# A change to a kernel

A Trainium2 kernel in raw Bass. Each change is traced through the code before it is run; then its result is given, and at the end why.

## The inputs

From the reference program:

~~~python
kernel_name = 'mk_gnn_preln_d4_gnn_r8_9b9afd'
~~~

The reference program's inputs, by name, type and shape:

~~~text
x: float32 [1250, 512]
src: int32 [20000]
dst: int32 [20000]
L0_gnn_W_l: float32 [512, 512]
L0_gnn_b_l: float32 [512]
L0_gnn_W_r: float32 [512, 512]
L0_gnn_gamma: float32 [512]
L0_gnn_beta: float32 [512]
L1_gnn_norm1_g: float32 [512]
L1_gnn_norm1_b: float32 [512]
L1_gnn_norm2_g: float32 [512]
L1_gnn_norm2_b: float32 [512]
L1_gnn_W_conv: float32 [512, 512]
L1_gnn_b_conv: float32 [512]
L1_gnn_Wq: float32 [512, 512]
L1_gnn_Wk: float32 [512, 512]
L1_gnn_Wv: float32 [512, 512]
L1_gnn_Wo: float32 [512, 512]
L1_gnn_proj: float32 [256, 64]
L2_gnn_Ws: float32 [8, 512, 64]
L2_gnn_Wb: float32 [8, 64]
L2_gnn_a_w: float32 [8, 128]
L2_gnn_a_b: float32 [8]
L3_gnn_W: float32 [512, 1536]
~~~

## The kernel

This version passes the check below. Parts that the changes do not touch are left out, as marked.

~~~python
from contextlib import ExitStack
import concourse.bass as bass
from concourse import mybir
ALU = mybir.AluOpType
ACT = mybir.ActivationFunctionType
AX = mybir.AxisListType.X
F32, BF16, F16 = mybir.dt.float32, mybir.dt.bfloat16, mybir.dt.float16
I32, I16 = mybir.dt.int32, mybir.dt.int16
RMAX = bass.bass_isa.ReduceOp.max
N, E, D = 1250, 20000, 512
TILES, ROWS = 10, 125
KD = D // 128
CHUNK = 125
CHUNKS = 4
GROUPS = E // (CHUNKS * CHUNK)
H, DH = 8, 64
VA = DH + 1
NPERF, MPERF = 256, 256
PB = NPERF // 128
# ... lines 20 to 25 left out
HEAD_HALF = 5
LEAD = 16
# ... lines 28 to 34 left out
QUAD = 4
BARRED = 2.0 ** 100
HINT = 2.0 ** -25
FLOOR = -18.0
# ... lines 39 to 44 left out
def block_at(ps, rows, t):
    at = 512 * (t // 4) + ROWS * (t % 4)
# ... lines 47 to 51 left out
def gnn_program(nc, a, out, layers=4):
    ctx = ExitStack()
    with ctx:
# ... lines 55 to 62 left out
        cntT = sb("cntT", [128, TILES, N], I16)
# ... lines 64 to 76 left out
        hint_c = sb("hint_c", [128, 1])
        barred_c = sb("barred_c", [128, 1])
# ... lines 79 to 92 left out
        scl1 = sb("scl1", [128, KD])
        shf1 = sb("shf1", [128, KD])
# ... lines 95 to 114 left out
        fold = sb("fold", [128, DH])
# ... lines 116 to 121 left out
        AW = 31808
        arena = sb("arena", [128, AW])
        def region(off, shape, dt=F32):
            n = 1
            for s in shape:
                n *= s
            words = (n * SIZE[dt] + 3) // 4
            assert off + words <= AW, (off, words)
            v = arena[:, off:off + words]
            if dt != F32:
                v = v.bitcast(dt)
            if len(shape) == 2:
                v = v.rearrange("p (a b) -> p a b", a=shape[0])
            if len(shape) == 3:
                v = v.rearrange("p (a b c) -> p a b c", a=shape[0], b=shape[1])
            if len(shape) == 4:
                v = v.rearrange("p (a b c d) -> p a b c d", a=shape[0], b=shape[1], c=shape[2])
            return v
        h_nm = region(0, [TILES, D])
        hT = region(6250, [KD, N])
        rdeg_b = region(11250, [N])
        pos_b = region(12500, [N])
        h_pair = [region(2560 * i, [TILES, D], F16) for i in range(2)]
        G = 13750
# ... lines 146 to 149 left out
        iota_h = region(G + 3900, [N], F16)
# ... lines 151 to 161 left out
        aggT = region(G, [KD, N])
        yT = region(G + 5000, [KD, N])
# ... lines 164 to 166 left out
        cntT_16 = [region(G + 14750 + 625 * i, [N], F16) for i in range(2)]
        oT = region(G + 16800, [KD, NPERF])
# ... lines 169 to 172 left out
        attnT = region(G + 1024, [KD, NPERF])
        sq = region(G + 4096, [2, KD * NPERF])
        kf = region(G + 4096, [H, PB * MPERF])
        qkT = region(G + 8192, [2, KD * NPERF])
        qfT = region(G + 10300, [H, PB * NPERF])
        v_perf = region(G + 16800, [PB, H, VA])
# ... lines 179 to 197 stand in the diff
        hT3 = region(5120, [KD, N])
        w_k, w_q, w_v = [region(10120 + 2048 * i, [KD, D]) for i in range(3)]
# ... lines 200 to 209 stand in the diff
        psS = [small[:, 0:512], small[:, 512:1024]]
        def shift_ps(h):
            return psW[1][0:3 * TILES, 1024:1024 + ROWS] if h == 0 else small[0:3 * TILES, 384:384 + ROWS]
        turned_a = psW[1][0:ROWS, 0:1024].rearrange("p (b c) -> p b c", b=2)[:, :, 0:4 * ROWS].rearrange("p b (c i) -> p b c i", i=ROWS)
# ... lines 214 to 219 left out
        def acc_view(ps):
            return ps[0:ROWS, 0:1024].rearrange("p (u c) -> p u c", u=2)[:, :, 0:HEAD_HALF * VA].rearrange(
                "p u (t d) -> p u t d", d=VA)
        names = """ident_set w_gat_in sel_set x_in edges_in vec_in w_in wv_in wo_in edges_f32 edges_turned
# ... lines 224 to 226 left out
            x_plus_h h1_made h_split cT_wide cT_used lo_wide lo_made lo_used agg_full agg_read w_turned
# ... lines 228 to 230 left out
            atT_out o_full o_out conv_full conv_out wx_full wx_out wa_made c_full
            c_out rows_full rows_out rows_kept cols_turned cols_out gat_w_in ln_made none_made hi_made lo_made2 bb0_in bb1_in
            tb0_in tb1_in max2_made shift_made shift_turned shift_row shift_kept shift_lo_in shift_hi_in masked2
            relu2_made z2_made exp2_made used2 acc2_full acc2_out turned2 ones_set acc_read proj3_full proj3_1 proj3_out v3_full v3_hi v3_out
            stack0_set stack1_set w_maxed w_spread fit_set log_set score3_full score3_read max3_made exp3_made turned3a turned3b
            hi3a hi3b lo3a lo3b pv3_full o3_out folded3 waits_taken var_ready root_out dve_done stored phase_done pool_done""".split()
        S = {n: sem(n) for n in names}
# ... lines 238 to 248 left out
        def after(eng, signal, count):
            if not isinstance(count, int) or count > 0:
                eng.wait_ge(S[signal], count)
        def split_cols(eng, done, dst, rest, src):
            part = [dst[:, i, :] if len(dst.shape) == 3 else dst[:, :, i, :] for i in range(3)]
            done(eng.tensor_copy(part[0], src))
            done(eng.tensor_tensor(rest, src, part[0], ALU.subtract))
            done(eng.tensor_copy(part[1], rest))
            return eng.tensor_tensor(part[2], rest, part[1], ALU.subtract)
# ... lines 258 to 260 left out
        def _(sp):
# ... lines 262 to 273 left out
            for r in range(2):
                sp.dma_start(proj_nat[:, :, DH * r:DH * r + DH],
# ... lines 276 to 279 left out
            sp.dma_start(w_b, a["L1_gnn_Wk"].rearrange(rows, p=128)).then_inc(S["w_in"], 16)
            sp.dma_start(wv, a["L1_gnn_Wv"].rearrange(rows, p=128)).then_inc(S["wv_in"], 16)
            sp.dma_start(wo, a["L1_gnn_Wo"].rearrange(rows, p=128)).then_inc(S["wo_in"], 16)
            phase_end(sp, 3)
# ... lines 284 to 290 stand in the diff
            phase_end(sp, 4)
            def sources_in(h):
                sp.dma_start(b_bc[h % 2], rows_kept[H + h, :].partition_broadcast(128)).then_inc(S[f"bb{h % 2}_in"], 16)
            def targets_in(h):
                sp.dma_start(t_bc[h % 2], rows_kept[h, :].partition_broadcast(128)).then_inc(S[f"tb{h % 2}_in"], 16)
            def shift_in(h, signal, lo, hi):
                parts3 = shift_kept[h, :].rearrange("(r i) -> r i", r=3)
                sp.dma_start(ln_hi[ROWS:128, lo:hi, :], parts3.unsqueeze(1).to_broadcast([3, hi - lo, N])).then_inc(S[signal], 16)
# ... lines 299 to 309 stand in the diff
                sp.wait_ge(S["shift_kept"], 16 * (h + 1))
                if h >= 1:
                    sp.wait_ge(S["masked2"], TILES * (h - 1) + HEAD_HALF)
                shift_in(h, "shift_lo_in", 0, HEAD_HALF)
                if 1 <= h < H - 1:
                    sp.wait_ge(S["relu2_made"], TILES * h)
                    targets_in(h + 1)
                if h + 2 < H:
                    sp.wait_ge(S["max2_made"], TILES * (h + 1))
                    sources_in(h + 2)
                if h >= 1:
                    sp.wait_ge(S["masked2"], TILES * h)
                shift_in(h, "shift_hi_in", HEAD_HALF, TILES)
# ... lines 323 to 327 left out
            def stack(h):
                g, b, own = h // 2, h % 2, slice(DH * (h % 2), DH * (h % 2) + DH)
                for dst, src in ((q_both[b][0:DH, :], q_hi), (q_both[b][DH:128, :], q_lo), (k_both[b][0:DH, :], k_hi),
                                 (k_both[b][DH:128, :], k_hi), (k_rest[b][0:DH, :], k_lo)):
                    sp.dma_start(dst, src[own, g, :]).then_inc(S[f"stack{b}_set"], 16)
# ... lines 333 to 342 left out
            for n, part in ((18, slice(0, D - DH)), (20, slice(D - DH, D))):
                sp.wait_ge(S["acc_read"], H + n)
                sp.dma_start(rows_out[:, :, part], x_nm[0:ROWS, :, part]).then_inc(S["stored"], 16)
# ... lines 346 to 348 left out
        def _(pool):
# ... lines 350 to 354 left out
            pool.memset(bar_c[:, :], BARRED).then_inc(S["bars_set"], 1)
# ... lines 356 to 381 left out
            for t in range(TILES):
                pool.wait_ge(S["h_made"], t + 1)
                pool.tensor_tensor(x_nm[0:ROWS, t, :], x_nm[0:ROWS, t, :], h32[t % RING][0:ROWS, :], ALU.add).then_inc(S["x_plus_h"], 1)
# ... lines 385 to 390 left out
            pool.memset(v_gat[0:ROWS, :, :, DH], 1.0).then_inc(S["ones_set"], 1)
# ... lines 392 to 407 left out
        def _(act):
            def copy(dst, src, **k):
                return act.activation(dst, src, ACT.Copy, **k)
            for n in range(2 * KD):
                act.wait_ge(S["w_turned"], n + 1)
                w = (w_a, w_b)[n // KD]
                copy(w[:, n % KD, :], psW[n % 2][:, 512 * (n // 2 % 3):512 * (n // 2 % 3) + 512]).then_inc(S["w_turn_read"], 1)
            def turned_counts(t, r):
# ... lines 416 to 419 left out
                copy(cntT[0:ROWS, lo:hi, t * ROWS:(t + 1) * ROWS], src).then_inc(S["counts_turn_read"], 1)
            for t in range(TILES):
# ... lines 422 to 426 left out
                copy(cnt_f[t % 3][0:ROWS, :], psW[t % 2][0:ROWS, 0:N], accum_out=deg_col[0:ROWS, t:t + 1]).then_inc(S["counts_f32"], 1)
                if t == 0:
                    act.wait_ge(S["bars_set"], 1)
                act.activation(mask[0:ROWS, t, :], psW[t % 2][0:ROWS, 0:N], ACT.Relu, bias=bar_c[0:ROWS, :], scale=-BARRED).then_inc(S["mask_made"], 1)
# ... lines 431 to 436 left out
            copy(row_sb[:, :], psS[1][0:3 * TILES, 0:ROWS]).then_inc(S["deg_row_out"], 1)
# ... lines 438 to 442 left out
            def scale_y(func):
                for half in range(2):
                    nodes = slice(half * HEAD_HALF * ROWS, (half + 1) * HEAD_HALF * ROWS)
                    for f in range(KD):
                        act.activation(yT[:, f, nodes], yT[:, f, nodes], func, bias=shf[:, f:f + 1],
                                       scale=scl[:, f:f + 1]).then_inc(S["y_scaled"], 1)
# ... lines 449 to 451 left out
            def relu_norm(l):
                take_root(ROWS, TILES)
                act.wait_ge(S["ln_ready"], l + 1)
                for t in range(TILES):
# ... lines 456 to 461 left out
                    act.activation(dst, x_nm[0:ROWS, t, :], ACT.Relu, bias=nbias[0:ROWS, t:t + 1],
                                   scale=rstd[0:ROWS, t:t + 1]).then_inc(S["h_made"], 1)
# ... lines 464 to 467 left out
            def widen(l, big):
                for half in range(2):
                    for j in range(TILES):
# ... lines 471 to 473 left out
                        elif n >= TILES:
                            act.wait_ge(S["agg_full"], 2 * l + half)
                        copy(cntT_16[j % 2][0:ROWS, :], cntT[0:ROWS, j, :]).then_inc(S["cT_wide"], 1)
                    with act.If(big > 0):
                        for j in range(TILES):
                            n = TILES * (2 * l + half) + j
                            if j >= 2:
                                act.wait_ge(S["lo_used"], n - 1)
# ... lines 482 to 487 stand in the diff
            widen(0, big)
            act.wait_ge(S["vec_in"], 16 * 10)
            act.wait_ge(S["x_plus_h"], TILES)
            for f in range(KD):
                act.wait_ge(S["y_full"], f + 1)
                act.activation(yT[:, f, :], psW[f % 2][:, 0:N], ACT.Identity, bias=bl_c[:, f:f + 1]).then_inc(S["y_out"], 1)
# ... lines 494 to 497 left out
            if layers >= 2:
                relu_norm(1)
                take_root(128, KD)
                for r in range(2):
                    act.wait_ge(S["qk_full"], r + 1)
                    act.mul(qkT[:, r, :], psW[r][:, 0:KD * NPERF], DH ** -0.25).then_inc(S["qk_out"], 1)
                act.wait_ge(S["proj_turned"], 1)
                copy(projT[:, :], psW[1][:, 1024:1024 + MPERF]).then_inc(S["proj_out"], 1)
                act.wait_ge(S["kbias_set"], 1)
                for h in range(H):
                    for b in range(PB):
                        e = act.activation(kf[:, h, MPERF * b:MPERF * b + MPERF], head_bank(h)[:, MPERF * b:MPERF * b + MPERF],
                                           ACT.Exp, bias=kbias[:, h, b:b + 1])
                    e.then_inc(S["kf_exp"], 1)
                for h in range(H):
                    act.wait_ge(S["uq_max"], h + 1)
                    for b in range(PB):
                        e = act.activation(qf[:, h, MPERF * b:MPERF * b + MPERF], head_bank(h)[:, MPERF * b:MPERF * b + MPERF],
                                           ACT.Exp, bias=qbias[:, h, b:b + 1])
                    e.then_inc(S["qf_exp"], 1)
                for h in range(H):
                    act.wait_ge(S["qf_turned"], h + 1)
                    copy(qfT[:, h, :], psS[h % 2][:, :]).then_inc(S["qfT_out"], 1)
                act.wait_ge(S["at_turned"], 1)
                copy(attnT.rearrange("p k n -> p (k n)"), psW[0][:, 0:KD * NPERF]).then_inc(S["atT_out"], 1)
                act.wait_ge(S["o_full"], 1)
# ... lines 524 to 547 stand in the diff
                    copy(w_row[:, :], shift_ps(h)).then_inc(S["shift_row"], 1)
                def positive_part(n):
                    h, t = divmod(n, TILES)
                    act.wait_ge(S[f"tb{h % 2}_in"], 16 * (h // 2 + 1))
                    after(act, "used2", n - RINGS + 1)
                    act.activation(ring[n % RINGS][0:ROWS, :], t_bc[h % 2][0:ROWS, :], ACT.Relu, scale=0.8,
                                   bias=b08[0:ROWS, h, t:t + 1]).then_inc(S["relu2_made"], 1)
                def acc_out(h):
                    after(act, "turned2", h)
# ... lines 557 to 571 stand in the diff
                positive_part(0)
                positive_part(1)
                for n in range(H * TILES):
                    h, t = divmod(n, TILES)
# ... lines 576 to 579 left out
                    act.activation(row, row, ACT.Exp, bias=b02[0:ROWS, h, t:t + 1]).then_inc(S["exp2_made"], 1)
# ... lines 581 to 586 left out
            if layers >= 4:
                relu_norm(3)
                for t in range(TILES):
# ... lines 590 to 592 left out
                    act.activation(v_pair[0:ROWS, t, :, 0, :], psS[t % 2][0:ROWS, :].rearrange("p (h d) -> p h d", h=H), ACT.Copy,
                                   scale=fit[0:ROWS, 0:1]).then_inc(S["v3_hi"], 1)
                for n in range(2 * KD):
                    act.wait_ge(S["proj3_full"], n + 1)
                    act.activation((k_hi, q_hi)[n // KD][:, n % KD, :], psW[n % 2][:, 0:N], ACT.Copy,
                                   scale=fit[:, 1 + n // KD:2 + n // KD]).then_inc(S["proj3_1"], 1)
                def upper(n):
                    pair, s = n // 2, n % 2
                    dst = turned[pair % 2][0:ROWS, :, s, :]
                    act.wait_ge(S["turned3a"], n + 1)
                    if s == 0:
                        after(act, "pv3_full", pair - 1)
                    act.mul(dst[:, 0:8, :].rearrange("p (b c) i -> p b c i", b=2), turned_a, UP).then_inc(S["hi3a"], 1)
                    act.wait_ge(S["turned3b"], n + 1)
                    act.mul(dst[:, 8:10, :], turned_b, UP).then_inc(S["hi3b"], 1)
                for n in range(H * TILES + 5):
                    if n >= 6 and n % 2 == 0:
# ... lines 610 to 616 stand in the diff
                        act.wait_ge(S["max3_made"], n + 1)
                        row = row3[n % ROWS3][0:ROWS, :]
                        act.activation(row, row, ACT.Exp, bias=neg_max[0:ROWS, n % TILES:n % TILES + 1], scale=unit[0:ROWS, 0:1],
                                       accum_out=den3[0:ROWS, n:n + 1]).then_inc(S["exp3_made"], 1)
            phase_end(act, 6)
        @block.vector
        def _(dve):
            done = Order(dve, S["dve_done"])
            tt, ts, stt = dve.tensor_tensor, dve.tensor_scalar, dve.scalar_tensor_tensor
# ... lines 626 to 647 left out
            done(ts(tile_hi, tile_lo, float(ROWS), None, ALU.add))
            done(tt(flag[0], largest, tile_lo.unsqueeze(2).to_broadcast(shape), ALU.is_ge))
            done(tt(flag[1], smallest, tile_hi.unsqueeze(2).to_broadcast(shape), ALU.is_lt))
            done(tt(flag[0], flag[0], flag[1], ALU.mult))
            done(tt(flag[1], flag[0], up, ALU.mult))
            done(dve.tensor_reduce(hi, flag[1], AX, ALU.max))
            done(tt(flag[1], flag[0], down, ALU.mult))
# ... lines 655 to 688 left out
            def rsqrt(dst, var):
                rows, cols = dst.shape
                ts(var_eps[0:rows, 0:cols], var, EPS, None, ALU.add).then_inc(S["var_ready"], 1)
# ... lines 692 to 694 left out
            def ln_stats(l):
# ... lines 696 to 702 left out
                stt(nbias[0:ROWS, :], mv[0:ROWS, :, 0], -1.0, rstd[0:ROWS, :], ALU.mult, ALU.mult).then_inc(S["ln_ready"], 1)
                for t in range(TILES):
                    dve.wait_ge(S["h_turned"], TILES * l + t + 1)
                    dve.tensor_copy((hT if l < 3 else hT3)[:, :, t * ROWS:(t + 1) * ROWS], psS[t % 2][:, 0:KD * ROWS].rearrange("p (k c) -> p k c", k=KD)).then_inc(S["hT_made"], 1)
                    if l < 2:
                        dve.wait_ge(S["h1_made"], TILES * l + t + 1)
                        stt(h_pair[1][0:ROWS, t, :], h32[t % RING][0:ROWS, :], HS, h_pair[0][0:ROWS, t, :], ALU.mult, ALU.subtract).then_inc(S["h_split"], 1)
            def low_counts(l, half, big):
                with dve.If(big > 0):
                    for j in range(TILES):
                        dve.wait_ge(S["lo_wide"], TILES * (2 * l + half) + j + 1)
                        tt(cntT_16[j % 2][0:ROWS, :], cntT[0:ROWS, j, :], cntT_16[j % 2][0:ROWS, :], ALU.subtract).then_inc(S["lo_made"], 1)
            def bn_over_nodes(src, ready, gamma, beta, s_out, b_out):
# ... lines 716 to 720 left out
                for f in range(KD):
                    s = dve.bn_aggr(bnv[:, f, :], bns[:, f, :, :].rearrange("p c s -> p (c s)"))
                done(s)
                rsqrt(s_out[:, :], bnv[:, :, 1])
# ... lines 725 to 730 stand in the diff
                    tt(x_nm[0:ROWS, t, :], x_nm[0:ROWS, t, :], psS[t % 2][0:ROWS, :], ALU.add).then_inc(S["x_updated"], 1)
                    if t >= 1:
                        dve.wait_ge(S["x_updated"], base + t)
                        x_stats(t - 1)
                dve.wait_ge(S["x_updated"], base + TILES)
            def sums(h, signal, steps):
                dve.wait_ge(S[signal], steps)
                acc = acc_view(small)
                rd = rden[0:ROWS, :]
                rd2 = rd.rearrange("p (u t) -> p u t", u=2)
                done(ts(rd2, acc[:, :, :, DH], TINY, None, ALU.max))
                done(dve.reciprocal(rd, rd))
                done(tt(head_sum[0:ROWS, :, :, :], acc[:, :, :, 0:DH], rd2.unsqueeze(3).to_broadcast([ROWS, 2, HEAD_HALF, DH]), ALU.mult))
                xs = x_nm[0:ROWS, :, :].rearrange("p t (h d) -> p t h d", h=H)[:, :, h, :]
                tt(xs, xs, head_sum[0:ROWS, :, :, :].rearrange("p u t d -> p (u t) d"), ALU.add).then_inc(S["acc_read"], 1)
# ... lines 746 to 748 left out
            done(blocks_out(dve.tensor_copy, pos_b, psW[0], 128))
            done(dve.tensor_reduce(bnd[:, 0, 0:1], pos_b[0:1, :], AX, ALU.max))
            done(ts(bnd[:, 0, 0:1], bnd[:, 0, 0:1], EXACT16, None, ALU.is_gt))
            done(dve.tensor_copy(bounds_i[:, 3 * TILES:3 * TILES + 1], bnd[:, 0, 0:1]))
            phase_end(dve, 1)
            big = has_big_count(dve)
            ln_stats(0)
            done(ts(rdeg_b, pos_b, 1.0, None, ALU.max))
            done(dve.reciprocal(rdeg_b, rdeg_b))
            done(ts(rdeg_b, rdeg_b, 1.0 / HS, None, ALU.mult))
            done(ts(pos_b, pos_b, 1.0, None, ALU.min))
            for k in range(KD):
                if k % 2 == 0:
                    low_counts(0, k // 2, big)
                    dve.wait_ge(S["agg_full"], k // 2 + 1)
                tt(aggT[:, k, :], psW[k % 2][:, 0:N], rdeg_b, ALU.mult).then_inc(S["agg_read"], 1)
            dve.wait_ge(S["vec_in"], 16 * 10)
            bn_over_nodes(yT, lambda f: dve.wait_ge(S["y_out"], f + 1), ga0_c, be0_c, scl, shf).then_inc(S["y_stats"], 1)
# ... lines 767 to 769 left out
            if layers >= 2:
                ln_stats(1)
                bn_over_nodes(hT, lambda f: dve.wait_ge(S["hT_made"], TILES * 2), g1_c, b1_c, scl1, shf1).then_inc(S["bn1_ready"], 1)
                done(dve.memset(v_perf[:, :, :, DH:VA], 1.0))
                dve.wait_ge(S["v_full"], 1)
                for b in range(PB):
                    c = dve.tensor_copy(v_perf[:, b, :, 0:DH], psS[b][:, :].rearrange("p (h d) -> p h d", h=H))
                c.then_inc(S["v_out"], 1)
                dve.wait_ge(S["qk_out"], 2)
                tt(sq, qkT, qkT, ALU.mult).then_inc(S["sq_made"], 1)
# ... lines 780 to 789 left out
                stt(kbias[:, :, :], kdiag[:, :, :], -1.0, kmaxa[:, :].unsqueeze(2).to_broadcast([128, H, PB]),
                    ALU.mult, ALU.subtract).then_inc(S["kbias_set"], 1)
                for h in range(H):
                    dve.wait_ge(S["kf_exp"], h + 1)
                    ts(kf[:, h, :], kf[:, h, :], MPERF ** -0.5, KEPS, ALU.mult, ALU.add).then_inc(S["kf_made"], 1)
                for h in range(H):
                    dve.wait_ge(S["uq_full"], h + 1)
                    done(dve.tensor_reduce(qmax[:, h, :], head_bank(h).rearrange("p (b m) -> p b m", b=PB), AX, ALU.max))
                    stt(qbias[:, h, :], qdiag[:, h, :], -1.0, qmax[:, h, :], ALU.mult, ALU.subtract).then_inc(S["uq_max"], 1)
                for h in range(H):
                    dve.wait_ge(S["qf_exp"], h + 1)
                    ts(qf[:, h, :], qf[:, h, :], MPERF ** -0.5, KEPS, ALU.mult, ALU.add).then_inc(S["qf_made"], 1)
                for h in range(H):
                    dve.wait_ge(S["kv_full"], h + 1)
                    dve.tensor_copy(kv_perf[:, h, :, :], psW[h % 2][:, 0:PB * VA].rearrange("p (b d) -> p b d", b=PB)).then_inc(S["kv_out"], 1)
                for h in range(H):
                    dve.wait_ge(S["at_full"], h + 1)
                    at = psW[h % 2][:, 512:512 + PB * VA].rearrange("p (b d) -> p b d", b=PB)
                    done(ts(pz[:, h, :], at[:, :, DH], KEPS, None, ALU.add))
                    done(dve.reciprocal(pz[:, h, :], pz[:, h, :]))
# ... lines 810 to 824 stand in the diff
                        done(tt(prod, w_gat[:, k, :, :], half, ALU.mult))
# ... lines 826 to 856 stand in the diff
                       ALU.add).then_inc(S["wx_out"], 1)
                def largest_source(q):
                    h, i = divmod(q, TILES)
                    if i == 0:
                        dve.wait_ge(S[f"bb{h % 2}_in"], 16 * (h // 2 + 1))
                        after(dve, "shift_made", h - 1)
                    after(dve, "max2_made", q)
                    take_wait()
# ... lines 865 to 886 stand in the diff
                    dve.wait_ge(S["relu2_made"], n + 1)
                    tt(row, psW[0][0:ROWS, 0:N], row, ALU.add).then_inc(S["z2_made"], 1)
                    if n + LEAD < H * TILES:
                        largest_source(n + LEAD)
                    if n % TILES == 4 and n >= TILES:
                        sums(n // TILES - 1, "turned2", n // TILES)
                    if n >= H * TILES - TILES:
# ... lines 894 to 899 stand in the diff
            phase_end(dve, 5)
            if layers >= 4:
                ln_stats(3)
# ... lines 903 to 907 left out
                done(ts(w_all[:, :], w_all[:, :], float(D), LEAST, ALU.mult, ALU.max))
                done(dve.reciprocal(fit[:, :], w_all[:, :]))
                ts(fit[:, :], fit[:, :], TOP16, None, ALU.mult).then_inc(S["fit_set"], 1)
                dve.wait_ge(S["fit_set"], 1)
                done(tt(unit[:, 3:4], fit[:, 1:2], fit[:, 2:3], ALU.mult))
                done(ts(unit[:, 1:2], unit[:, 3:4], DH ** 0.5, None, ALU.mult))
                done(dve.reciprocal(unit[:, 0:1], unit[:, 1:2]))
                done(ts(unit[:, 2:3], unit[:, 0:1], -1.0, None, ALU.mult))
                done(ts(unit[:, 3:4], fit[:, 0:1], UP, None, ALU.mult))
                def scaled_logs(t):
                    dve.wait_ge(S["log_set"], t + 1)
                    return ts(log_tile(t)[0:ROWS, :], log_tile(t)[0:ROWS, :], unit[0:ROWS, 1:2], LOWEST, ALU.mult, ALU.max)
                for t in range(TILES):
                    dve.wait_ge(S["v3_hi"], t + 1)
                    stt(v_pair[0:ROWS, t, :, 1, :], psS[t % 2][0:ROWS, :].rearrange("p (h d) -> p h d", h=H), fit[0:ROWS, 0:1],
                        v_pair[0:ROWS, t, :, 0, :], ALU.mult, ALU.subtract).then_inc(S["v3_out"], 1)
                    scaled_logs(t).then_inc(S["log_set"], 1)
                for n in range(2 * KD):
                    hi, lo = ((k_hi, k_lo), (q_hi, q_lo))[n // KD]
                    dve.wait_ge(S["proj3_1"], n + 1)
                    stt(lo[:, n % KD, :], psW[n % 2][:, 0:N], fit[:, 1 + n // KD:2 + n // KD], hi[:, n % KD, :],
                        ALU.mult, ALU.subtract).then_inc(S["proj3_out"], 1)
                def lower(n):
                    dst = turned[n // 2 % 2][0:ROWS, :, :, :]
# ... lines 932 to 934 left out
                    stt(wide(2 + s), turned_a, UP, wide(s), ALU.mult, ALU.subtract).then_inc(S["lo3a"], 1)
                    dve.wait_ge(S["hi3b"], n + 1)
                    stt(dst[:, 8:10, 2 + s, :], turned_b, UP, dst[:, 8:10, s, :], ALU.mult, ALU.subtract).then_inc(S["lo3b"], 1)
                def add_quad(q):
# ... lines 939 to 942 left out
                    for i in range(QUAD):
                        h, t = divmod(QUAD * q + i, TILES)
                        own = x_nm[0:ROWS, t, DH * h:DH * h + DH]
                        at = 512 + DH * (QUAD * (q % 2) + i)
                        m = stt(own, small[0:ROWS, at:at + DH], den3[0:ROWS, QUAD * q + i:QUAD * q + i + 1], own, ALU.mult, ALU.add)
                    m.then_inc(S["acc_read"], 1)
                dve.wait_ge(S["log_set"], 2 * TILES)
                for n in range(H * TILES + 2):
                    if n < H * TILES:
# ... lines 952 to 955 left out
                        dve.tensor_tensor_reduce(row3[n % ROWS3][0:ROWS, :], psW[0][0:ROWS, 0:N], log_tile(t)[0:ROWS, :], 1.0, LOWEST,
                                                 ALU.add, ALU.max, mcol[0:ROWS, t:t + 1]).then_inc(S["score3_read"], 1)
                        dve.wait_ge(S["score3_read"], n + 1)
                        ts(neg_max[0:ROWS, t:t + 1], mcol[0:ROWS, t:t + 1], unit[0:ROWS, 2:3], CAP, ALU.mult, ALU.min).then_inc(S["max3_made"], 1)
# ... lines 960 to 966 left out
        def _(pe):
# ... lines 968 to 973 left out
            for s in range(2):
                for g in range(CHUNKS):
                    at = (CHUNKS * s + g) * GROUPS
# ... lines 977 to 983 left out
            for n in range(2 * KD):
# ... lines 985 to 987 left out
                for o in range(KD):
                    at = 512 * (n // 2 % 3) + 128 * o
# ... lines 990 to 1051 left out
            def aggregate(l, big):
                def tile(half, j, start):
                    for kk in range(2):
                        k = 2 * half + kk
                        if start and half == 1:
                            pe.wait_ge(S["agg_read"], l * KD + kk + 1)
# ... lines 1058 to 1062 left out
                for half in range(2):
# ... lines 1064 to 1073 left out
                    m.then_inc(S["agg_full"], 1)
            def turn_back(base):
                for t in range(TILES):
                    if t % HEAD_HALF == 0:
                        pe.wait_ge(S["y_scaled"], KD * (2 * (base // TILES) + t // HEAD_HALF + 1))
# ... lines 1079 to 1083 left out
            big = has_big_count(pe)
            turn_h(0)
            aggregate(0, big)
            for f in range(KD):
                pe.wait_ge(*((S["y_out"], f - 1) if f >= 2 else (S["agg_read"], KD - 1 + f)))
                for k in range(2 * KD):
                    w, r = ((w_b, hT), (w_a, aggT))[k // KD]
                    if f == 0 and k == KD:
                        pe.wait_ge(S["agg_read"], KD)
# ... lines 1093 to 1096 left out
            if layers >= 2:
# ... lines 1098 to 1116 left out
                for r in range(2):
                    for hh in range(H // 2):
                        for b in range(PB):
                            at = 2 * ((r * H // 2 + hh) * PB + b)
# ... lines 1121 to 1124 left out
                def features(r, h):
                    p = slice(DH * (h % 2), DH * (h % 2) + DH)
                    for b in range(PB):
                        at = NPERF * (h // 2) + 128 * b
# ... lines 1129 to 1168 left out
                for k in range(KD):
                    for b in range(PB):
                        m = turn(psW[0][:, NPERF * k + 128 * b:NPERF * k + 128 * b + 128], attn[:, b, 128 * k:128 * k + 128], 128)
# ... lines 1172 to 1174 left out
                for f in range(KD):
                    for k in range(KD):
                        m = pe.matmul(psW[1][:, NPERF * f:NPERF * f + NPERF], wo[:, k, 128 * f:128 * f + 128], attnT[:, k, :],
# ... lines 1178 to 1180 left out
                aggregate(1, big)
                pe.wait_ge(S["w_in"], 16 * 5)
                for f in range(KD):
                    if f >= 2:
                        pe.wait_ge(S["conv_out"], f - 1)
                    if f == 0:
                        pe.wait_ge(S["agg_read"], 2 * KD - 1)
                    for k in range(KD):
                        if f == 0 and k == KD - 1:
                            pe.wait_ge(S["agg_read"], 2 * KD)
                        m = wide_matmul(pe, psW[f % 2], 128, w_a[:, k, 128 * f:128 * f + 128], aggT[:, k, :], k == 0, k == KD - 1)
# ... lines 1192 to 1196 left out
            if layers >= 3:
# ... lines 1198 to 1201 left out
                for k in range(KD):
                    m = wide_matmul(pe, psW[0], 2 * H, wa[:, k, :], hT[:, k, :], k == 0, k == KD - 1)
                m.then_inc(S["rows_full"], 1)
                for t in range(TILES):
                    if t >= 2:
                        pe.wait_ge(S["wx_out"], t - 1)
                    for k in range(KD):
# ... lines 1209 to 1215 stand in the diff
                        m.then_inc(S["cols_turned"], 1)
                def shift_turn(h):
                    pe.wait_ge(S["shift_made"], h + 1)
                    pe.matmul(shift_ps(h), parts[0:ROWS, :, :].rearrange("p r t -> p (r t)"), ident_bf[0:ROWS, 0:ROWS],
                              start=True, stop=True).then_inc(S["shift_turned"], 1)
                def barred(n):
                    h, t = divmod(n, TILES)
                    if t % HEAD_HALF == 0:
                        pe.wait_ge(S["shift_hi_in" if t else "shift_lo_in"], 16 * (h + 1))
                    if n == 0:
                        pe.wait_ge(S["lo_made2"], TILES)
                    after(pe, "z2_made", n)
                    for lo, hi in PIECES:
                        pe.matmul(psW[0][0:ROWS, lo:hi], sel_w[:, 0:ROWS], ln_hi[:, t, lo:hi], start=True, stop=False)
                    for lo, hi in PIECES:
                        m = pe.matmul(psW[0][0:ROWS, lo:hi], ident_neg[0:ROWS, 0:ROWS], ln_lo[0:ROWS, t, lo:hi], start=False, stop=True)
                    m.then_inc(S["masked2"], 1)
                def weigh2(n):
                    h, t = divmod(n, TILES)
                    pe.wait_ge(S["exp2_made"], n + 1)
                    for c, (lo, hi) in enumerate(PIECES):
                        if t == 0 and h >= 1:
                            pe.wait_ge(S["acc2_out"], 3 * (h - 1) + c + 1)
                        m = pe.matmul(psW[1][0:VA, lo:hi], v_gat[0:ROWS, t, h, :], ring[n % RINGS][0:ROWS, lo:hi],
# ... lines 1240 to 1243 left out
                def turn_out(h):
                    pe.wait_ge(S["acc2_out"], 3 * (h + 1))
                    after(pe, "acc_read", h)
                    for t in range(TILES):
                        m = turn(acc_view(small)[:, t // HEAD_HALF, t % HEAD_HALF, :], o_rows[0:VA, t * ROWS:(t + 1) * ROWS], VA)
                    m.then_inc(S["turned2"], 1)
                pe.wait_ge(S["wx_out"], TILES)
# ... lines 1251 to 1270 left out
            if layers >= 4:
# ... lines 1272 to 1287 left out
                def score(n):
# ... lines 1289 to 1291 left out
                    after(pe, "score3_read", n)
                    own = slice(t * ROWS, (t + 1) * ROWS)
                    b = h % 2
                    wide_matmul(pe, psW[0], ROWS, q_both[b][:, own], k_both[b], True, False)
                    wide_matmul(pe, psW[0], ROWS, q_both[b][0:DH, own], k_rest[b][0:DH, :], False, True).then_inc(S["score3_full"], 1)
                def turn_tile(n):
                    row = row3[n % ROWS3]
                    pe.wait_ge(S["exp3_made"], n + 1)
                    after(pe, "lo3a", n)
# ... lines 1301 to 1303 left out
                    after(pe, "lo3b", n)
# ... lines 1305 to 1307 left out
                def weigh_pair(pair, blocks):
                    h = 2 * pair // TILES
                    if blocks[0] == 0:
# ... lines 1311 to 1318 stand in the diff
                    pe.wait_ge(S["o3_out"], pair + 1)
                    q = pair // 2
# ... lines 1321 to 1329 stand in the diff
                pe.wait_ge(S["acc_read"], H)
                score(0)
                for n in range(H * TILES + 5):
                    if 2 <= n < H * TILES + 2:
# ... lines 1334 to 1361 left out
~~~

## The check

Each version is built for the chip and then run in the instruction-level simulator with its race detector on. The run must end, and the outputs must be finite and agree with the reference within bounds. A version can fail by a data race, a semaphore race, a deadlock, NaN or inf, wrong values, a read of memory that it has not written, or a refusal by the build. The simulator fills memory that was never written with NaN and refuses most reads of bytes that still belong to an earlier tile. The race detector takes semaphore waits and drains, with what follows from them, as order. Queue order serves between TensorE's matmuls and transposes, except in the row-tile case below; on another engine it does not order a compute instruction's write after an earlier compute instruction's read, whatever the distance. It also counts as data races, when nothing orders them, two engines on one PSUM bank and 32-partition quadrant, reads included; two matmuls from different row tiles of one tiling mode into one bank and quadrant; and two Pool instructions in which different Q7 cores both read or both write the same 16 partitions, the cores being counted from each operand's start partition. A wait on an engine's compute instruction covers its earlier compute instructions. Most reads of SBUF or PSUM bytes last written under another tensor's name are refused, padding included.

## Change 1, to the kernel above

~~~diff
--- before.py
+++ after.py
@@ -179,19 +179,19 @@
         kv_perf = region(G + 8192, [H, PB, VA])
         h_gat = region(G + 6250, [TILES, D])
         ln_hi = region(0, [TILES, N], BF16)
-        ln_lo = region(G, [TILES, N], F16)
+        ln_lo = cntT[:, :, :].bitcast(F16)
         ln_row = [region(o, [N]) for o in (11250, 5000)]
         none_row = [region(12500 + 625 * i, [N], BF16) for i in range(2)]
-        v_gat = region(G + 6250, [TILES, H, VA])
+        v_gat = region(G + 5000, [TILES, H, VA])
         w_gat = region(G + 12700, [KD, H, DH])
-        a_rows = region(G + 14750, [H, 2 * DH])
-        wb_row = region(G + 15774, [H, DH])
-        prod = region(G + 16286, [H, DH])
+        a_rows = region(G + 8750, [H, 2 * DH])
+        wb_row = region(G + 16000, [H, DH])
+        prod = region(G + 7500, [H, DH])
         ab_row = region(G + 18050, [H])
         tb_rows = region(G + 16800, [N])
-        b_bc = [region(o, [N]) for o in (G + 11450, G + 12700)]
-        t_bc = [region(G + 13950 + 1250 * i, [N]) for i in range(2)]
-        junk = region(G + 16450, [N], BF16)
+        b_bc = [region(G + 1250 * i, [N]) for i in range(2)]
+        t_bc = [region(G + 2500 + 1250 * i, [N]) for i in range(2)]
+        junk = region(G + 16512, [N], BF16)
         ring = [region(6250 + 1250 * i, [N]) for i in range(RINGS)]
         o_rows = region(12500, [N])
         mask = cnt[:, :, :].bitcast(BF16)
@@ -200,10 +200,13 @@
         k_hi, k_lo, q_hi, q_lo = [region(o, [KD, N], F16) for o in (0, 2500, 21504, 24004)]
         v_pair = region(16384, [TILES, H, 2, DH], F16)
         q_both, k_both, k_rest = [[region(10120 + 1875 * b + 625 * i, [N], F16) for b in range(2)] for i in range(3)]
-        o_wide = [region(13870 + 500 * i, [2, 2 * ROWS]) for i in range(2)]
+        o_sum = [region(13870 + 250 * i, [2 * ROWS]) for i in range(2)]
         turned = [region(5120 + 2500 * i, [TILES, 4, ROWS], F16) for i in range(2)]
         row3 = [region(26504 + 1250 * i, [N]) for i in range(ROWS3)]
+        log_last = region(AW - N, [N])
         def log_tile(t):
+            if t == TILES - 1:
+                return log_last
             return (cnt, cntT)[t // HEAD_HALF][:, :, :].rearrange("p t n -> p (t n)").bitcast(F32)[:, N * (t % HEAD_HALF):N * (t % HEAD_HALF) + N]
         psW = [ctx.enter_context(nc.psum_tensor(f"wide{i}", [128, 1536], F32)) for i in range(2)]
         small = ctx.enter_context(nc.psum_tensor("small", [128, 1024], F32))
@@ -284,7 +287,6 @@
             sp.dma_start(w_a, a["L1_gnn_W_conv"].rearrange(rows, p=128)).then_inc(S["w_in"], 16)
             for k in range(KD):
                 sp.dma_start(w_gat[:, k, :, :], a["L2_gnn_Ws"][:, 128 * k:128 * k + 128, :].rearrange("h p d -> p h d")).then_inc(S["w_gat_in"], 16)
-            sp.wait_ge(S["agg_full"], 4)
             sp.dma_start(wb_row.rearrange("p h d -> p (h d)"), a["L2_gnn_Wb"].rearrange("h d -> (h d)").partition_broadcast(128)).then_inc(S["gat_w_in"], 16)
             sp.dma_start(a_rows.rearrange("p h d -> p (h d)"), a["L2_gnn_a_w"].rearrange("h d -> (h d)").partition_broadcast(128)).then_inc(S["gat_w_in"], 16)
             sp.dma_start(ab_row, a["L2_gnn_a_b"].partition_broadcast(128)).then_inc(S["gat_w_in"], 16)
@@ -299,11 +301,10 @@
             sp.wait_ge(S["rows_out"], 1)
             sp.dma_start(rows_kept, tb_rows[0:2 * H, :]).then_inc(S["rows_kept"], 16)
             sp.wait_ge(S["rows_kept"], 16)
-            sources_in(0)
-            sp.wait_ge(S["wx_out"], TILES)
-            targets_in(0)
-            sources_in(1)
-            targets_in(1)
+            for h in range(2):
+                sources_in(h)
+            for h in range(2):
+                targets_in(h)
             for h in range(H):
                 sp.wait_ge(S["shift_row"], h + 1)
                 sp.dma_start(shift_kept[h, :].rearrange("(q c) -> q c", c=ROWS), w_row[:, :]).then_inc(S["shift_kept"], 16)
@@ -482,6 +483,13 @@
                             else:
                                 act.wait_ge(S["cT_used"], TILES * (2 * l + half) + TILES - 1 + j)
                             copy(cntT_16[j % 2][0:ROWS, :], cntT[0:ROWS, j, :]).then_inc(S["lo_wide"], 1)
+            def log_counts(t):
+                own, pair = ln_row[t % 2 if t < TILES - 1 else 0], none_row[t % 2]
+                after(act, "lo_made2", t - 1 if t < TILES - 1 else t)
+                act.activation(own[0:ROWS, :], cntT[0:ROWS, t, :], ACT.Ln, bias=hint_c[0:ROWS, :]).then_inc(S["ln_made"], 1)
+                after(act, "hi_made", t - 1)
+                act.activation(pair[0:ROWS, :], cntT[0:ROWS, t, :], ACT.Identity, bias=barred_c[0:ROWS, :],
+                               scale=BARRED).then_inc(S["none_made"], 1)
             phase_end(act, 1)
             big = has_big_count(act)
             relu_norm(0)
@@ -524,24 +532,22 @@
                 copy(oT.rearrange("p k n -> p (k n)"), psW[1][:, 0:KD * NPERF]).then_inc(S["o_out"], 1)
                 phase_end(act, 3)
                 widen(1, big)
+                act.wait_ge(S["agg_full"], 4)
+                act.wait_ge(S["agg_read"], 2 * KD)
                 for f in range(KD):
+                    log_counts(2 * f)
+                    log_counts(2 * f + 1)
                     act.wait_ge(S["conv_full"], f + 1)
                     act.activation(yT[:, f, :], psW[f % 2][:, 0:N], ACT.Relu, bias=bc_c[:, f:f + 1]).then_inc(S["conv_out"], 1)
                 take_root(128, KD)
                 act.wait_ge(S["y_stats"], 2)
                 scale_y(ACT.Identity)
+                log_counts(TILES - 2)
             else:
                 phase_end(act, 3)
             phase_end(act, 4)
             if layers >= 3:
                 relu_norm(2)
-                def log_counts(t):
-                    own, pair = ln_row[t % 2 if t < TILES - 1 else 0], none_row[t % 2]
-                    after(act, "lo_made2", t - 1 if t < TILES - 1 else t)
-                    act.activation(own[0:ROWS, :], cntT[0:ROWS, t, :], ACT.Ln, bias=hint_c[0:ROWS, :]).then_inc(S["ln_made"], 1)
-                    after(act, "hi_made", t - 1)
-                    act.activation(pair[0:ROWS, :], cntT[0:ROWS, t, :], ACT.Identity, bias=barred_c[0:ROWS, :],
-                                   scale=BARRED).then_inc(S["none_made"], 1)
                 def shift_out(h):
                     act.wait_ge(S["shift_turned"], h + 1)
                     after(act, "shift_kept", 16 * h)
@@ -557,15 +563,12 @@
                     for c, (lo, hi) in enumerate(PIECES):
                         act.wait_ge(*((S["acc2_full"], 2 * h + c + 1) if c < 2 else (S["used2"], TILES * (h + 1))))
                         copy(o_rows[0:VA, lo:hi], psW[1][0:VA, lo:hi]).then_inc(S["acc2_out"], 1)
-                log_counts(0)
-                log_counts(1)
+                log_counts(TILES - 1)
                 act.wait_ge(S["c_full"], 1)
                 copy(c_col[:, :], psW[1][0:2 * H, 512:513]).then_inc(S["c_out"], 1)
                 act.wait_ge(S["c_out"], 1)
                 act.wait_ge(S["rows_full"], 1)
                 act.activation(tb_rows[0:2 * H, :], psW[0][0:2 * H, 0:N], ACT.Identity, bias=c_col[:, :]).then_inc(S["rows_out"], 1)
-                for t in range(2, TILES):
-                    log_counts(t)
                 shift_out(0)
                 act.wait_ge(S["cols_out"], 1)
                 act.wait_ge(S["lo_made2"], TILES)
@@ -610,7 +613,7 @@
                         pair = (n - 6) // 2
                         act.wait_ge(S["pv3_full"], pair + 1)
                         after(act, "folded3", pair - 1)
-                        copy(o_wide[pair % 2].rearrange("p s c -> p (s c)"), small[:, 0:4 * ROWS]).then_inc(S["o3_out"], 1)
+                        copy(o_sum[pair % 2], small[:, 0:2 * ROWS]).then_inc(S["o3_out"], 1)
                     if 2 <= n < H * TILES + 2:
                         upper(n - 2)
                     if n < H * TILES:
@@ -725,6 +728,14 @@
                 done(tt(s_out[:, :], s_out[:, :], gamma, ALU.mult))
                 done(tt(b_out[:, :], bnv[:, :, 0], s_out[:, :], ALU.mult))
                 return tt(b_out[:, :], beta, b_out[:, :], ALU.subtract)
+            def log_parts(t):
+                own, pair = ln_row[t % 2 if t < TILES - 1 else 0][0:ROWS, :], none_row[t % 2][0:ROWS, :]
+                dve.wait_ge(S["ln_made"], t + 1)
+                dve.wait_ge(S["none_made"], t + 1)
+                after(dve, "lo_made2", t if t >= 8 else 0)
+                tt(ln_hi[0:ROWS, t, :], own, pair, ALU.min).then_inc(S["hi_made"], 1)
+                dve.wait_ge(S["hi_made"], t + 1)
+                stt(ln_lo[0:ROWS, t, :], ln_hi[0:ROWS, t, :], FLOOR, own, ALU.max, ALU.subtract).then_inc(S["lo_made2"], 1)
             def add_back(base):
                 for t in range(TILES):
                     dve.wait_ge(S["z_turned"], base + t + 1)
@@ -810,15 +821,6 @@
                     tt(attn[:, :, h * DH:(h + 1) * DH], at[:, :, 0:DH], pz[:, h, :].unsqueeze(2).to_broadcast([128, PB, DH]),
                        ALU.mult).then_inc(S["at_out"], 1)
                 phase_end(dve, 3)
-                for k in range(KD):
-                    if k % 2 == 0:
-                        low_counts(1, k // 2, big)
-                        dve.wait_ge(S["agg_full"], 2 + k // 2 + 1)
-                    done(stt(aggT[:, k, :], psW[k % 2][:, 0:N], scl1[:, k:k + 1], rdeg_b, ALU.mult, ALU.mult))
-                    stt(aggT[:, k, :], pos_b, shf1[:, k:k + 1], aggT[:, k, :], ALU.mult, ALU.add).then_inc(S["agg_read"], 1)
-                for f in range(KD):
-                    tt(hT[:, f, 0:NPERF], hT[:, f, 0:NPERF], oT[:, f, :], ALU.add)
-                    done(ts(hT[:, f, NPERF:N], hT[:, f, NPERF:N], oT[:, f, NPERF - 1:NPERF], None, ALU.add))
                 def score_weights(r):
                     own, half = slice(H * r, H * r + H), a_rows[:, :, DH * r:DH * r + DH]
                     for k in range(KD):
@@ -826,31 +828,34 @@
                         done(dve.tensor_reduce(wa[:, k, own], prod, AX, ALU.add))
                     done(tt(prod, wb_row, half, ALU.mult))
                     return dve.tensor_reduce(c16[:, own], prod, AX, ALU.add)
-                def add_conv(f):
-                    dve.wait_ge(S["conv_out"], f + 1)
-                    done(tt(yT[:, f, :], yT[:, f, :], hT[:, f, :], ALU.add))
-                    if f == 0:
+                for f in range(KD):
+                    tt(hT[:, f, 0:NPERF], hT[:, f, 0:NPERF], oT[:, f, :], ALU.add)
+                    done(ts(hT[:, f, NPERF:N], hT[:, f, NPERF:N], oT[:, f, NPERF - 1:NPERF], None, ALU.add))
+                for k in range(KD):
+                    if k == KD // 2:
                         dve.wait_ge(S["w_gat_in"], 16 * KD)
                         dve.wait_ge(S["gat_w_in"], 48)
                         done(score_weights(0))
                         done(tt(c16[:, 0:H], c16[:, 0:H], ab_row, ALU.add))
-                    if f == 1:
                         score_weights(1).then_inc(S["wa_made"], 1)
+                    if k % 2 == 0:
+                        low_counts(1, k // 2, big)
+                        dve.wait_ge(S["agg_full"], 2 + k // 2 + 1)
+                    done(stt(aggT[:, k, :], psW[k % 2][:, 0:N], scl1[:, k:k + 1], rdeg_b, ALU.mult, ALU.mult))
+                    stt(aggT[:, k, :], pos_b, shf1[:, k:k + 1], aggT[:, k, :], ALU.mult, ALU.add).then_inc(S["agg_read"], 1)
+                def add_conv(f):
+                    for t in range(max(2 * f - 1, 0), 2 * f + 1):
+                        log_parts(t)
+                    dve.wait_ge(S["conv_out"], f + 1)
+                    done(tt(yT[:, f, :], yT[:, f, :], hT[:, f, :], ALU.add))
                 bn_over_nodes(yT, add_conv, g2_c, b2_c, scl, shf).then_inc(S["y_stats"], 1)
+                log_parts(2 * KD - 1)
                 add_back(TILES)
             else:
                 phase_end(dve, 3)
             phase_end(dve, 4)
             if layers >= 3:
                 ln_stats(2)
-                def log_parts(t):
-                    own, pair = ln_row[t % 2 if t < TILES - 1 else 0][0:ROWS, :], none_row[t % 2][0:ROWS, :]
-                    dve.wait_ge(S["ln_made"], t + 1)
-                    dve.wait_ge(S["none_made"], t + 1)
-                    after(dve, "lo_made2", t if t >= 8 else 0)
-                    tt(ln_hi[0:ROWS, t, :], own, pair, ALU.min).then_inc(S["hi_made"], 1)
-                    dve.wait_ge(S["hi_made"], t + 1)
-                    stt(ln_lo[0:ROWS, t, :], ln_hi[0:ROWS, t, :], FLOOR, own, ALU.max, ALU.subtract).then_inc(S["lo_made2"], 1)
                 def values(t):
                     dve.wait_ge(S["wx_full"], t + 1)
                     tt(v_gat[0:ROWS, t, :, 0:DH], psS[t % 2][0:ROWS, :].rearrange("p (h d) -> p h d", h=H), wb_row[0:ROWS, :, :],
@@ -865,22 +870,19 @@
                     dve.tensor_tensor_reduce(junk[0:ROWS, :], b_bc[h % 2][0:ROWS, :], mask[0:ROWS, i, :], 1.0, 2 * NEG, ALU.subtract, ALU.max,
                                              b_max[0:ROWS, h % 2, i:i + 1]).then_inc(S["max2_made"], 1)
                 dve.wait_ge(S["gat_w_in"], 48)
-                for t in range(HEAD_HALF):
-                    log_parts(t)
-                    values(t)
+                log_parts(TILES - 2)
+                log_parts(TILES - 1)
+                values(0)
                 dve.wait_ge(S["cols_turned"], 1)
                 cols = psW[1][0:ROWS, 0:TILES * 2 * H].rearrange("p (t q) -> p q t", t=TILES)
                 dve.tensor_copy(tcol[0:ROWS, :, :], cols[:, 0:H, :])
                 ts(b08[0:ROWS, :, :], cols[:, H:2 * H, :], 0.8, None, ALU.mult)
                 ts(b02[0:ROWS, :, :], cols[:, H:2 * H, :], 0.2, None, ALU.mult).then_inc(S["cols_out"], 1)
-                for t in range(TILES):
-                    largest_source(t)
-                    if t % 2 == 1:
-                        values(HEAD_HALF + t // 2)
-                for t in range(HEAD_HALF, TILES):
-                    log_parts(t)
-                for q in range(TILES, LEAD):
+                values(1)
+                for q in range(LEAD):
                     largest_source(q)
+                    if q % 2 == 1:
+                        values(2 + q // 2)
                 for n in range(H * TILES):
                     row = ring[n % RINGS][0:ROWS, :]
                     dve.wait_ge(S["masked2"], n + 1)
@@ -894,6 +896,8 @@
                         t = n - (H - 1) * TILES
                         if t == 0:
                             dve.wait_ge(S["max2_made"], H * TILES)
+                        if t > HEAD_HALF:
+                            dve.wait_ge(S["log_set"], t)
                         tt(log_tile(t)[0:ROWS, :], ln_hi[0:ROWS, t, :], ln_lo[0:ROWS, t, :], ALU.subtract).then_inc(S["log_set"], 1)
                 sums(H - 1, "turned2", H)
                 SUM_STEPS = 3
@@ -1209,7 +1213,7 @@
                         m = pe.matmul(psS[t % 2][0:ROWS, :], hT[:, k, t * ROWS:(t + 1) * ROWS],
                                       w_gat[:, k, :, :].rearrange("p h d -> p (h d)"), start=(k == 0), stop=(k == KD - 1))
                     m.then_inc(S["wx_full"], 1)
-                    if t == 2:
+                    if t == 0:
                         pe.wait_ge(S["rows_out"], 1)
                         for i in range(TILES):
                             m = turn(psW[1][0:ROWS, 2 * H * i:2 * H * i + 2 * H], tb_rows[0:2 * H, i * ROWS:(i + 1) * ROWS], 2 * H)
@@ -1311,8 +1315,10 @@
                         pe.wait_ge(S["lo3b"], 2 * pair + 2)
                         after(pe, "o3_out", pair)
                     for j in blocks:
-                        m = pe.matmul(small[:, 0:4 * ROWS], v_pair[0:ROWS, j, h, :, :].rearrange("p c d -> p (c d)"),
-                                      turned[pair % 2][0:ROWS, j, :, :].rearrange("p c i -> p (c i)"), start=(j == 0), stop=(j == TILES - 1))
+                        for part in range(2):
+                            m = pe.matmul(small[:, 0:2 * ROWS], v_pair[0:ROWS, j, h, :, :].rearrange("p c d -> p (c d)"),
+                                          turned[pair % 2][0:ROWS, j, 2 * part:2 * part + 2, :].rearrange("p c i -> p (c i)"),
+                                          start=(j == 0 and part == 0), stop=(j == TILES - 1 and part == 1))
                     if blocks[-1] == TILES - 1:
                         m.then_inc(S["pv3_full"], 1)
                 def fold_pair(pair):
@@ -1321,9 +1327,7 @@
                     after(pe, "acc_read", H + q - 1 if q >= 2 else 0)
                     for s in range(2):
                         at = 512 + DH * (QUAD * (q % 2) + 2 * (pair % 2) + s)
-                        for part in range(2):
-                            m = pe.matmul(small[0:ROWS, at:at + DH], o_wide[pair % 2][:, part, s * ROWS:(s + 1) * ROWS], fold[:, :],
-                                          start=(part == 0), stop=(part == 1))
+                        m = pe.matmul(small[0:ROWS, at:at + DH], o_sum[pair % 2][:, s * ROWS:(s + 1) * ROWS], fold[:, :], start=True, stop=True)
                     m.then_inc(S["folded3"], 1)
                 pe.wait_ge(S["proj3_out"], 2 * KD)
                 pe.wait_ge(S["v3_out"], TILES)
~~~

### Trace

1. Hunks in order.
 - Views: `ln_lo` becomes `cntT` bitcast to F16. `v_gat`, `a_rows`, `wb_row`, `prod`, `b_bc`, `t_bc` and `junk` move. `o_sum` replaces `o_wide`, and `log_last` is added.
 - SP: `agg_full` 4 leaves the gat loads and `wx_out` leaves the first `t_bc`/`b_bc` loads.
 - ACT: `log_counts` moves to phase 4 for tiles 0 to 8, with tile 9 in phase 5. The evacuation becomes `small[:, 0:250]`.
 - DVE: `log_parts` moves to phase 4. The hT additions and score weights come earlier. Phase 5 is reordered, and a `log_set` wait is added.
 - PE: the column turn runs at t == 0. Both parts accumulate in one PSUM range, and fold takes one matmul.

2. Gat loads without `agg_full`. With offsets from G, `cntT_16` is 14750..16000, which the old `a_rows` and `wb_row` hit. Now `wb_row` is 16000..16512, `a_rows` 8750..9774, `prod` 7500..8012. Their earlier users (among them kf 4096..8192, qkT 8192..10240, kv_perf) belong to phase 3 or before, and SP runs `phase_end(sp, 3)` before these loads. No live overlap.

3. `prod` and `a_rows` lie inside yT (5000..10000). Can ACT write yT before the score weights end? DVE runs them at k == 2, before `agg_read` 7 and 8. ACT takes `act.wait_ge(S["agg_read"], 2 * KD)` before the first yT write, and that wait covers earlier DVE instructions. The waits on `w_gat_in` and `gat_w_in` precede the reads. Closed.

4. Early log buffers. `ln_row[0]` is rdeg_b, `none_row` is pos_b, `ln_row[1]` 5000..6250 and `ln_hi` 0..6250 touch `h_pair` (0..5120). rdeg_b and pos_b are last read by the two stt at k = 3, the second of them that of `agg_read` 8; PE ends with h_pair at `agg_full` 4. ACT waits for both, and DVE's `ln_hi` writes follow `ln_made`. hT at 6250..11250 is untouched.

5. `ln_lo[t]` overwrites `cntT[t]`. Readers: ACT widen and both log_counts activations, covered by `ln_made` and `none_made` at t+1. DVE's own `low_counts` reads feed `lo_made`, PE, then `agg_full` 4, which DVE waits for. The mask lives in `cnt`. Tensor name stays cntT, and only rows 0:125 are used, so no unwritten row appears.

6. Deadlock run.
 - f=0: ACT makes logs 0, 1 and conv_out 1; DVE takes log 0, then conv_out 1.
 - f=1: ACT log 2 needs `lo_made2` 1; log 3 needs 2, given by `add_conv(1)` whose range is 1, 2. Its log_parts(1) comes before its conv_out wait.
 - f=3: log 6 needs 5, given in `add_conv(2)` (3, 4); log 7 needs 6, given at the start of `add_conv(3)` (5, 6).
 - After that DVE takes log 7, already made. ACT log 8 needs 7, satisfied. In phase 5, log 9 needs `lo_made2` 9 from log_parts(8), whose inputs exist from phase 4. Every wait is met by an earlier instruction.

7. `ln_hi` tiles 8 and 9 (5000..6250) lie on `ln_row[1]`, last used by tile 7. `after(dve, "lo_made2", t if t >= 8 else 0)` demands 8 before tile 8 is written, and tile 9 uses `ln_row[0]`. Ordered.

8. Phase 5 addresses: b_bc 0..2500, t_bc 2500..5000, v_gat 5000..10200, w_gat 12700..14748. The bc buffers no longer touch w_gat, so the removed `wx_out` wait protected nothing that remains. aggT was last read in phase 4 and SP passes `phase_end(sp, 4)`. v_gat lies over h_gat (6250..11370); values(0) waits `wx_full` 1, after PE's turns. The Pool memset's guard is left out, though the old v_gat covered all of h_gat and needed that same guard.

9. `junk` 16512..17137 overlaps tb_rows (16800..18050). DVE waits `cols_turned`, and `bb0_in` follows SP's `rows_kept` wait, so both tb_rows readers are done. `wb_row` ends exactly at 16512.

10. Column turn at t == 0: PE waits `rows_out`, ACT's `rows_out` follows log 9, and DVE runs log_parts(8), (9) before values(0). No cycle. It writes psW[1] bank 0; `c_col` was in bank 1 and read before `rows_out`. values: 0, 1, then odd q from 1 to 15 give 2..9, all ten. PE's t == 2 waits `wx_out` 1, from values(0).

11. Final logs. log_tile(5) is cntT words 0..1250, that is ln_lo tiles 0, 1; (6) is 2, 3; (7) is 4, 5; (8) is 6, 7. At t=5 no `log_set` wait is made. Is the write after DVE's reads of tiles 0, 1 unordered? `masked2` 76 requires `after(pe, "z2_made", n)` with n=75, so z2 of n=74 is complete, and it covers log steps 0 to 3. PE's reads are covered by `masked2` too. At t=8 tile 7's read is covered by `log_set` 8. Tile 9 would read and write overlapping bytes, but it goes to `log_last`.

12. `log_last` is 30558..31808. junk, tb_rows and ab_row are dead there: `max2_made` 80 is waited for at t=0. row3 begins at 26504. Three rows end at 30254; a fourth would reach 31504 and collide. ROWS3's line is left out, so no fault can be rested on it.

13. PV. For each j, two matmuls write `small[:, 0:250]`; start only at j=0, part 0, and stop at j=9, part 1. The Trainium skill states that matmuls without the first flag accumulate where the bit is set, so the high and low parts add as the old two folds did. Output is one bank. o_sum is 250 words; slices of 125 are legal stationary operands against fold [128, 64]. `folded3` and `o3_out` keep their guards.

14. hT += oT moves ahead of the aggregation. PE's aggregate reads h_pair, not hT; the add still precedes `add_conv`. Same values.

15. Weighing: no printed fault. The riskiest access is the `ln_lo` write over cntT and its later reuse as F32 logs, closed by `none_made`, `masked2` and `dve.wait_ge(S["log_set"], t)`. The residual doubt is row3 against `log_last`. A pass is the forecast.

Verdict before the run: it passes the check (chance of passing: 80 in 100).

### Result

The version passed the check. It also gave the right result on a Trainium2 chip.

## Why change 1 passed

A near version failed with a data race:

~~~text
RaceCondition: Single-core race (core 0)
WRITE(cntT) without proper synchronization with prior op READ(cntT) which is DVE instruction #1071, but this WRITE is only synchronized with DVE instructions through #1070.
Prior Instruction I-5073 : DVE TensorTensor out=[dt.float32@cntT_set+2500:[[6250, 125], [1, 1250]]] in=[dt.bfloat16@arena_set+8750:[[63616, 125], [1, 1250]], dt.float16@cntT_set+8750:[[12500, 125], [1, 1250]]] op=AluOpType.subtract  update:S[log_set]++1
[cut]
~~~

From that version to this one:

~~~diff
--- before.py
+++ after.py
@@ -897,4 +897,6 @@
                         if t == 0:
                             dve.wait_ge(S["max2_made"], H * TILES)
+                        if t > HEAD_HALF:
+                            dve.wait_ge(S["log_set"], t)
                         tt(log_tile(t)[0:ROWS, :], ln_hi[0:ROWS, t, :], ln_lo[0:ROWS, t, :], ALU.subtract).then_inc(S["log_set"], 1)
                 sums(H - 1, "turned2", H)
~~~

The riskiest place is the last head's log loop, because `ln_lo` is now `cntT` viewed as F16 while `log_tile(t)` for t = 5 to 8 writes `cntT` as F32. `log_tile(8)` covers words 3750 to 5000, which hold `ln_lo` tiles 6 and 7. Tile 7 is read by the preceding log step.

The near version's message names that read: `dt.float16@cntT_set+8750`, 7 × 1250, with output at `cntT_set+2500`, which is `log_tile(7)`. The writer is cut, but the only later log write over those bytes is t = 8.

At n = 78, `masked2` 79 needs PE's `after(pe, "z2_made", n)`, so it proves DVE only through z2 of n = 77. By the printed order that is #1070, with log step 7 next as #1071, as the message says. The added `dve.wait_ge(S["log_set"], t)` demands 8 at t = 8 and so covers step 7.

At t = 5, 6 and 7, `masked2` already covers log steps 0 to 3, 0 to 4 and 0 to 5, while the highest tiles overwritten are 1, 3 and 5. Tile 9 would overlap its own input, so `log_last` takes it.

The rule comes from the check and the message: Vector queue order does not order a write after an earlier read. Whether the near version harms a chip was not run.

The trace in hindsight. The forecast was right. Step 11 decided it: "At t=8 tile 7's read is covered by `log_set` 8" is the very pair the near version left open, and its count at t = 5 (`z2_made` 75, log steps 0 to 3) recounts correctly.

The pass settles step 12's doubt about a collision between `row3` and `log_last`, as far as the check sees, and step 8's doubt about the Pool memset guard. Step 8 inferred that guard from the old overlap; its line is left out. Step 14's "PE's aggregate reads h_pair, not hT" and the PE link in step 5 also rested on left-out lines.

To carry over. When a buffer is moved under another that a loop later overwrites in a different element size, list which old tiles each write covers, and check that the wait before that write reaches the last reader on the same Vector queue, not only the step before it.
